# A change to a kernel

A Trainium2 kernel in raw Bass. Each change is traced through the code before it is run; then its result is given, and at the end why.

## The inputs

The reference program's inputs, by name, type and shape:

~~~text
x: float32 [128, 64, 128]
ctx_1024: float32 [128, 64, 128]
mask_1x1xSxS2_if1: int32 [1, 1, 64, 64]
mask_BxS2_if1: int32 [128, 64]
g_xattn: float32 [4]
g_ffn: float32 [4]
L0_xattn_Wq: float32 [128, 128]
L0_xattn_Wk: float32 [128, 128]
L0_xattn_Wv: float32 [128, 128]
L0_xattn_Wp: float32 [128, 128]
L0_xattn_bp: float32 [128]
L0_ffn_ln_gamma: float32 [128]
L0_ffn_ln_beta: float32 [128]
L0_ffn_router_w: float32 [8, 128]
L0_ffn_gate_up_w: float32 [8, 768, 128]
L0_ffn_down_w: float32 [8, 128, 384]
L0_ffn_shared_gate_up_w: float32 [256, 128]
L0_ffn_shared_down_w: float32 [128, 128]
L1_xattn_Wq: float32 [128, 128]
L1_xattn_bq: float32 [128]
L1_xattn_Wk: float32 [128, 128]
L1_xattn_bk: float32 [128]
L1_xattn_Wv: float32 [128, 128]
L1_xattn_bv: float32 [128]
L1_xattn_Wo: float32 [128, 128]
L1_xattn_bo: float32 [128]
L1_ffn_gate_w: float32 [8, 128]
L1_ffn_gate_b: float32 [8]
L1_ffn_rms_w: float32 [8]
L1_ffn_w1: float32 [8, 128, 256]
L1_ffn_b1: float32 [8, 256]
L1_ffn_w2: float32 [8, 256, 128]
L1_ffn_b2: float32 [8, 128]
L2_xattn_w_q: float32 [128, 128]
L2_xattn_w_k: float32 [128, 128]
L2_xattn_w_v: float32 [128, 128]
L2_xattn_w_o: float32 [128, 128]
L2_ffn_weight: float32 [128, 128]
L2_ffn_bias: float32 [128]
L3_xattn_Wq: float32 [16, 128, 8]
L3_xattn_bq: float32 [16, 8]
L3_xattn_Wk: float32 [16, 128, 8]
L3_xattn_bk: float32 [16, 8]
L3_xattn_Wv: float32 [16, 128, 8]
L3_xattn_bv: float32 [16, 8]
L3_xattn_Wo: float32 [128, 128]
L3_xattn_bo: float32 [128]
L3_ffn_router_w: float32 [8, 128]
L3_ffn_w1: float32 [8, 512, 128]
L3_ffn_b1: float32 [8, 512]
L3_ffn_w2: float32 [8, 128, 512]
L3_ffn_b2: float32 [8, 128]
~~~

## The kernel

This version passes the check below. Parts that the changes do not touch are left out, as marked.

~~~python
from contextlib import ExitStack
import numpy as np
import concourse.bass as bass
from concourse import mybir
F32 = mybir.dt.float32
F16 = mybir.dt.float16
BF16 = mybir.dt.bfloat16
F8 = mybir.dt.float8e4
I32 = mybir.dt.int32
ALU = mybir.AluOpType
ACT = mybir.ActivationFunctionType
AX = mybir.AxisListType.X
P = 128
BATCH, SEQ, D = 128, 64, 128
# ... lines 15 to 17 left out
LT = 4
CW = LT * P
CHUNKS = TILES // LT
NP = CHUNKS + 1
# ... lines 22 to 29 left out
GROUPS = {1: [2 * E]}
K0 = 4
N_CONST = 19
N_INIT = 17
# ... lines 34 to 41 stand in the diff
SLOT = 256
NB = 2 * TOK // SLOT + E
XROWS = E * (REGION + SLOT)
YROWS = 2 * TOK + 2 * E * SLOT
# ... lines 46 to 50 left out
def program(nc, a, out):
    xg = nc.dram_tensor("xg", (XROWS, XW), F32, kind="Internal").ap()
    yg = nc.dram_tensor("yg", (YROWS, D), F32, kind="Internal").ap()
    with ExitStack() as ctx:
# ... lines 55 to 59 left out
        def sem(name):
            sems[name] = ctx.enter_context(nc.semaphore(name))
            return sems[name]
        x_sb = sb("x_sb", [P, (TILES + LT) * D])
        work = sb("work", [P, 4096])
        sc = work[:, 0:2048].rearrange("p (b h k) -> p b h k", b=2, h=H)
        pT = work[:, 2048:4096].rearrange("p (b n) -> p b n", b=2)
        hbuf = work[:, 0:2560].rearrange("p (b n) -> p b n", b=5)
# ... lines 68 to 78 stand in the diff
        ctxT = sb("ctxT", [P, 2, CW])
        w_att = sb("w_att", [P, 6, D])
        xn = sb("xn", [P, LT, D])
        xT = sb("xT", [P, 2, CW])
        qT = sb("qT", [P, 2, CW])
        kT = sb("kT", [P, CW])
# ... lines 85 to 88 left out
        gbo = sb("gbo", [P, D])
# ... lines 90 to 92 left out
        ident = sb("ident", [P, P])
# ... lines 94 to 100 left out
        tg = sb("tg", [P, 8])
        st = sb("st", [P, LT, 6])
        mv = sb("mv", [P, LT, 2])
        ve = sb("ve", [P, LT])
        rstd = sb("rstd", [P, LT])
        mhalf = sb("mhalf", [P, LT])
        eps = sb("eps", [P, LT])
# ... lines 108 to 135 left out
        mst = sb("mst", [P, GT, 6])
        mmv = sb("mmv", [P, GT, 2])
        mrstd = sb("mrstd", [P, 2, GT])
# ... lines 139 to 156 left out
        wq16 = sb("wq16", [P, D], BF16)
        bias2 = sb("bias2", [P, D])
# ... lines 159 to 161 left out
        psY = psum("psY", 512)
        psX = psum("psX", 512)
# ... lines 164 to 167 left out
        const_in, x_in, kexp_in = map(sem, ("const_in", "x_in", "kexp_in"))
        ctx_in = [sem("ctx_in0"), sem("ctx_in1")]
        watt_in, wffn_in, mask_in, out_done, x_rest = map(sem, ("watt_in", "wffn_in", "mask_in", "out_done", "x_rest"))
        init, setup, wq_ok, phase_done = map(sem, ("init", "setup", "wq_ok", "phase_done"))
        ln_mv, ln_eps, ln_rstd, ln_xn = map(sem, ("ln_mv", "ln_eps", "ln_rstd", "ln_xn"))
        xt_ps, xt_sb = map(sem, ("xt_ps", "xt_sb"))
        q_ps, q_ev, rope1, kt_ok, v_ok = map(sem, ("q_ps", "q_ev", "rope1", "kt_ok", "v_ok"))
        s_ps, s_max, s_sub, p_ok, t_ps, pt_ok, pv_ps, rd_ok, at_sb = map(
            sem, ("s_ps", "s_max", "s_sub", "p_ok", "t_ps", "pt_ok", "pv_ps", "rd_ok", "at_sb"))
        s_go, ln_d = map(sem, ("s_go", "ln_d"))
        bv_ok, gb_ps, gb_ok, x_b, y_ps, x_up = map(sem, ("bv_ok", "gb_ps", "gb_ok", "x_b", "y_ps", "x_up"))
        m_ok, b2_ps, b2_ok = map(sem, ("m_ok", "b2_ps", "b2_ok"))
        x_g = sem("x_g")
        FF = {}
        for n in (1,):
            FF[n] = {k: sem(f"{k}{n}") for k in ("up_ps", "act_ok", "dn_ps", "g_done", "r_ps", "r_seq", "r_act", "r_exp")}
# ... lines 184 to 204 stand in the diff
            return per * u + plus if i is None else i * (2 * per) + (per * u + plus)
        def barrier(e, n):
            e.drain().then_inc(phase_done, 1)
            e.wait_ge(phase_done, 5 * (n + 1))
        def xs(i, u, t, n=1):
            if i is None:
                return x_sb[:, (u * LT + t) * D:(u * LT + t + n) * D]
            return x_sb[:, bass.ds(i * (2 * CW) + (u * LT + t) * D, n * D)]
# ... lines 213 to 222 left out
        def ahead(u, s, by):
            return u + (s + by) // LT, (s + by) % LT
        def v3(ap, n):
            return ap.rearrange("p (a b) -> p a b", a=n)
        block = ctx.enter_context(nc.Block())
        @block.sync
        def _(sp):
# ... lines 230 to 253 left out
            def attention(lay):
# ... lines 255 to 274 left out
                def masks(i, u):
                    at = slice(u * LT, u * LT + LT) if i is None else bass.ds(sp.snap(i * (2 * LT) + u * LT), LT)
                    sp.wait_ge(m_ok, val(i, u, 1, 1))
                    for b in range(2):
                        src = a["mask_bk"][:, b, at, :]
                        sp.dma_start(m_int[:, b, :, :], src.broadcast_to([P, LT, SEQ])).then_inc(mask_in, 16)
# ... lines 281 to 305 left out
                def turn(i, u):
                    ctx_load(i, u + 3)
                    if lay == 1 and u + 3 < CHUNKS:
                        y_load(i, u + 3)
                    if lay == 2:
                        masks(i, u + 2)
                    spread_k(i, u + 2)
# ... lines 313 to 325 left out
            def experts(lay):
                m = MO[lay]
                sp.wait_ge(m["tab"], 1)
                for x in range(E):
                    row = sp.value_load(padrow[0:1, x:x + 1], min_val=0, max_val=XROWS - SLOT)
# ... lines 331 to 337 left out
                def rows_in(j):
# ... lines 339 to 342 left out
                    row = sp.value_load(table[0:1, j, 0:1], min_val=0, max_val=XROWS - SLOT)
                    sp.dma_start(xin[:, b, :, :], xg[bass.ds(row, SLOT), :].rearrange("(t p) d -> p t d", p=P))                        .then_inc(m[f"xl{b}"], 16)
                for j in range(NB):
                    rows_in(j)
            def results_in():
                m = MO[3]
                for u in range(CHUNKS):
                    if u >= 4:
                        sp.wait_ge(m["c_ok"], u - 3)
                    sp.dma_start(yfin[u % 4], yg[u * 2 * CW:(u + 1) * 2 * CW, :].rearrange("(t p c) d -> p t c d", p=P, c=2))\
                        .then_inc(m[f"yi{u % 4}"], 16)
            attention(0)
            barrier(sp, 0)
            barrier(sp, 1)
            experts(0)
            barrier(sp, 2)
            attention(1)
            barrier(sp, 3)
# ... lines 361 to 371 stand in the diff
            e = pool
            for s in CREDITED:
                e.sem_inc(s, K0)
# ... lines 375 to 397 left out
            def ln(ph, i, u):
                n = val(i, u, 1, ph * NP + 1)
                e.wait_ge(ln_mv, n)
                e.tensor_tensor(ve[:, :], mv[:, :, 1], eps[:, :], ALU.add).then_inc(ln_eps, 1)
                e.wait_ge(ln_eps, n)
                e.tensor_tensor(rstd[:, :], ve[:, :], mhalf[:, :], ALU.pow).then_inc(ln_rstd, 1)
# ... lines 404 to 440 left out
            def attention(lay):
# ... lines 442 to 453 left out
                def turn(i, u):
# ... lines 455 to 463 left out
                turn(None, 0)
                turn(None, 1)
                with e.Fori(0, (CHUNKS - 4) // 2) as i:
                    turn(i, 2)
# ... lines 468 to 473 stand in the diff
                    b = (c % 2) * LT
                    e.wait_ge(m["mv"], c + 1)
                    e.tensor_scalar(mrstd[:, 0, b:b + LT], mmv[:, b:b + LT, 1], EPS, None, ALU.add).then_inc(m["ve"], 1)
                    e.wait_ge(m["ve"], c + 1)
                    e.tensor_tensor(mrstd[:, 1, b:b + LT], mrstd[:, 0, b:b + LT],
                                    mhalf[:, 0:1].broadcast_to([P, LT]), ALU.pow).then_inc(m["rstd"], 1)
                def scatter(k):
                    g, c, t0 = k // 8, k // 4 % 2, 2 * (k % 4)
                    if k % 8 == 0:
                        e.wait_ge(m["seq"], MSTEPS[lay] * (g + 1))
                    for t in range(t0, t0 + 2):
                        e.indirect_dma_start(
                            out=xg, out_offset=bass.IndirectOffsetOnAxis(ap=posi[:, g, c, t:t + 1], axis=0),
                            in_=ring[g % 4][:, t, :], in_offset=None, bounds_check=XROWS - 1)\
                            .then_inc(m[f"sd{g % 4}"], 16)
# ... lines 489 to 513 left out
            def dispatch(lay):
# ... lines 515 to 517 left out
                def norm(g):
# ... lines 519 to 525 left out
                        e.tensor_scalar(mrstd[:, g % 2, :], mmv[:, :, 1], EPS, None, ALU.add).then_inc(m["ve"], 1)
# ... lines 527 to 548 left out
            def feed_forward(lay):
                ln(FFP[lay], None, 0)
                if lay == 1:
                    route1(None, 0)
                with e.Fori(0, CHUNKS // 2) as i:
                    for u in range(2):
                        ln(FFP[lay], i, u + 1)
                        if lay == 1:
                            route1(i, u + 1)
            def results_out(lay):
# ... lines 559 to 568 left out
            attention(0)
            barrier(e, 0)
            dispatch(0)
            barrier(e, 1)
            results_out(0)
            barrier(e, 2)
            attention(1)
# ... lines 576 to 589 stand in the diff
                e.tensor_tensor(y[:, :, 0, :], y[:, :, 0, :], y[:, :, 1, :], ALU.add).then_inc(MO[3]["y2"], 1)
        @block.scalar
        def _(act):
            e = act
# ... lines 594 to 596 left out
            e.activation(tg[:, :], tg[:, :], ACT.Tanh).then_inc(setup, 1)
            def xt(ph, i, u):
                n = val(i, u, 1, ph * NP + 1)
                e.wait_ge(xt_ps, n)
                if i is not None or u >= 2:
# ... lines 602 to 604 left out
                    else:
                        e.wait_ge(FF[1]["up_ps"], val(i, u - 1, sum(GROUPS[1]), K0))
                e.activation(xT[:, u % 2, :], psX[:, :], ACT.Copy).then_inc(xt_sb, 1)
# ... lines 608 to 612 left out
            def k_out(lay, i, u):
# ... lines 614 to 624 left out
            def v_out(lay, i, u):
# ... lines 626 to 640 left out
            def q_out(lay, i, u):
                if i is not None or u >= 2:
                    e.wait_ge(s_ps, val(i, u - 1, LT, K0 + lay * NS))
                kw = {} if lay in (0, 2) else {"bias": vec[:, (8 if lay == 1 else 9):(9 if lay == 1 else 10)]}
                q_use(lay, i, u, QUSES[lay] - 1, qT[:, u % 2, :], scale=ATTN_SCALE, **kw)
            def exps(lay, i, u, s):
                e.wait_ge(s_sub, val(i, u, LT, K0 + lay * NS + s + 1))
                e.activation(sc[:, s % 2], sc[:, s % 2], ACT.Exp).then_inc(p_ok, 1)
            def p_high(lay, i, u, s):
                e.wait_ge(t_ps, val(i, u, LT, K0 + lay * NT + s + 1))
                e.wait_ge(pv_ps, val(i, u, LT, K0 + lay * TILES + s - 1))
                e.activation(pT[:, s % 2, :], psT[:, :], ACT.Copy).then_inc(pt_ok, 1)
            def inverse(lay, i, u):
                e.wait_ge(pv_ps, val(i, u, LT, K0 + lay * TILES + LT))
                e.wait_ge(at_sb, val(i, u, 1, K0 + lay * CHUNKS))
                e.activation(rden[:, :], psY[:, :], ACT.Ln).then_inc(ln_d, 1)
                e.wait_ge(ln_d, val(i, u, 1, lay * CHUNKS + 1))
                e.activation(rden[:, :], rden[:, :], ACT.Exp, scale=-1.0).then_inc(rd_ok, 1)
# ... lines 659 to 666 left out
            def attention(lay):
# ... lines 668 to 678 left out
                def turn(i, u):
                    for s in range(LT):
# ... lines 681 to 688 left out
                        if s == 2:
                            k_out(lay, i, u + 2)
                    inverse(lay, i, u)
                turn(None, 0)
                turn(None, 1)
                with e.Fori(0, (CHUNKS - 4) // 2) as i:
                    turn(i, 2)
# ... lines 696 to 701 stand in the diff
                    e.wait_ge(m["xt_ps"], c + 1)
                    if c >= 1:
                        e.wait_ge(m["r_ps"], c)
                    e.activation(v32[:, :], psX[:, :], ACT.Copy).then_inc(m["xt_sb"], 1)
                def logits_out(c):
                    e.wait_ge(m["r_ps"], c + 1)
                    if c >= 2:
                        e.wait_ge(m["seq"], MSTEPS[lay] * (c // 2 - 1) + 2)
                    b = c % 2 * LT * E
                    e.activation(lgt[:, b:b + LT * E], psX[:, 0:LT * E], ACT.Copy).then_inc(m["lg"], 1)
                def expo(g):
                    e.wait_ge(m["seq"], MSTEPS[lay] * g + 2)
                    e.activation(mlg[:, 1, :], mlg[:, 0, :], ACT.Exp).then_inc(m["exp"], 1)
                def rank_out(g):
                    e.wait_ge(m["rank_ps"], g + 1)
                    if g >= 1:
                        e.wait_ge(m["seq"], MSTEPS[lay] * (g - 1) + 21)
                    e.activation(rnk[:, :], psX[:, GT * E:2 * GT * E], ACT.Copy).then_inc(m["rk"], 1)
# ... lines 720 to 730 left out
                for u in range(CHUNKS + 4):
                    inside = u < CHUNKS
# ... lines 733 to 759 left out
            def feed_forward(lay):
                if lay == 2:
                    return
                ph = FFP[lay]
# ... lines 764 to 816 left out
            def experts(lay):
# ... lines 818 to 827 left out
                def weights_in(j):
# ... lines 829 to 833 left out
                    row = e.value_load(table[0:1, j, 1:2], min_val=0, max_val=(E - 1) * P)
# ... lines 835 to 866 left out
            attention(0)
            barrier(e, 0)
            dispatch(0)
            barrier(e, 1)
            experts(0)
            barrier(e, 2)
            attention(1)
# ... lines 874 to 886 stand in the diff
                e.dma_start(out_t[:, u * LT:(u + 1) * LT, :],
                            x_sb[:, u * CW:(u + 1) * CW].rearrange("p (t d) -> p t d", d=D)).then_inc(out_done, 16)
            e.wait_ge(out_done, 16 * CHUNKS)
        @block.tensor
        def _(pe):
# ... lines 892 to 894 left out
            def ln_t(ph, i, u):
                n = val(i, u, 1, ph * NP + 1)
                e.wait_ge(ln_xn, n)
                if ph in ATT and (i is not None or u >= 4):
                    e.wait_ge(x_up, val(i, u - 4, 1, K0 + ATT.index(ph) * CHUNKS + 1))
                if ph in ATT and i is None and u in (1, 2, 3):
                    e.wait_ge(xt_sb, ph * NP + u)
                if ph not in ATT and (i is not None or u > 0):
                    e.wait_ge(xt_sb, val(i, u, 1, ph * NP))
# ... lines 904 to 910 left out
            def k_proj(lay, i, u):
                e.wait_ge(ctx_in[u % 2], ctx_count(lay, i, u))
                for j, w in enumerate((1, 4) if lay == 0 else (1,)):
                    q_free(lay, i, u, j)
                    e.matmul(psQ[:, :], w_att[:, w, :], ctxT[:, u % 2, :], start=True, stop=True).then_inc(q_ps, 1)
            def v_proj(lay, i, u):
                for j, w in enumerate((2, 5) if lay == 0 else (2,)):
                    q_free(lay, i, u, j + (2 if lay == 0 else 1))
                    for t in range(2 * LT):
                        for par in range(2):
                            m = e.matmul(psQ[64 * par:64 * par + 64, t * SEQ:(t + 1) * SEQ], ctxT[:, u % 2, t * SEQ:(t + 1) * SEQ],
                                         w_att[:, w, 64 * par:64 * par + 64], start=True, stop=True)
                    m.then_inc(q_ps, 1)
            def q_proj(lay, i, u):
                e.wait_ge(xt_sb, val(i, u, 1, ATT[lay] * NP + 1))
                q_free(lay, i, u, QUSES[lay] - 1)
                e.matmul(psQ[:, :], w_att[:, 0, :], xT[:, u % 2, :], start=True, stop=True).then_inc(q_ps, 1)
            def scores(lay, i, u, s):
# ... lines 929 to 951 left out
            def p_turn(lay, i, u, s):
                e.wait_ge(p_ok, val(i, u, LT, lay * NS + s + 1))
                e.wait_ge(pt_ok, val(i, u, LT, lay * NT + s + K0))
                for r in range(PAIRS):
                    m = e.transpose(psT[:, r * P:(r + 1) * P], sc[:, s % 2, 2 * r:2 * r + 2, :].rearrange("p a b -> p (a b)"), ident[:, :])
                m.then_inc(t_ps, 1)
            def weigh(lay, i, u, s):
# ... lines 959 to 984 left out
            def out_proj(lay, i, u):
                e.wait_ge(at_sb, val(i, u, 1, lay * CHUNKS + 1 + K0))
                if i is not None or u + 3 <= CHUNKS:
                    e.wait_ge(xt_sb, val(i, u + 3, 1, ATT[lay] * NP + 1))
                elif u >= 1:
                    e.wait_ge(x_up, val(i, u, 1, lay * CHUNKS + K0))
                for t in range(LT):
                    m = e.matmul(psX[:, t * D:(t + 1) * D], aT[:, t * P:(t + 1) * P], w_att[:, 3, :], start=True, stop=True)
                m.then_inc(y_ps, 1)
            def attention(lay):
# ... lines 995 to 1005 left out
                def turn(i, u):
                    for s in range(LT):
# ... lines 1008 to 1018 left out
                        if s == 3 and (i is not None or u > 0):
                            out_proj(lay, i, u - 1)
                turn(None, 0)
                turn(None, 1)
                with e.Fori(0, (CHUNKS - 4) // 2) as i:
                    turn(i, 2)
                    turn(i, 3)
# ... lines 1026 to 1031 stand in the diff
                    e.wait_ge(m["xn"], c + 1)
                    e.wait_ge(x_up, K0 + lay * CHUNKS + c + 2 if c + 2 <= CHUNKS else K0 + (lay + 1) * CHUNKS)
                    for t in range(LT):
                        mm = e.transpose(psX[:, t * P:(t + 1) * P], ring[c // 2 % 4][:, c % 2 * LT + t, 0:D], ident[:, :])
                    mm.then_inc(m["xt_ps"], 1)
                def route(c):
                    e.wait_ge(m["xt_sb"], c + 1)
                    for t in range(LT):
                        mm = e.matmul(psX[:, t * E:(t + 1) * E], v32[:, t * P:(t + 1) * P], rw[:, 2, :], start=True, stop=True)
                    mm.then_inc(m["r_ps"], 1)
                def rank(g):
                    e.wait_ge(m["seq"], MSTEPS[lay] * g + 18)
# ... lines 1044 to 1061 left out
                for u in range(CHUNKS + 4):
                    inside = u < CHUNKS
# ... lines 1064 to 1102 left out
            def dispatch(lay):
                m = MO[lay]
                def turn_x(g, c):
                    n = 2 * g + c
                    if c == 0:
                        e.wait_ge(m["xn"], g + 1)
                    if n >= 1:
                        e.wait_ge(m["xt_sb"], n)
                    for t in range(LT):
                        mm = e.transpose(psX[:, t * P:(t + 1) * P], gio[:, g % 2, c * LT + t, 0:D], ident[:, :])
                    mm.then_inc(m["xt_ps"], 1)
# ... lines 1114 to 1161 left out
            def experts(lay):
                m, n = MO[lay], HB[lay]
                def turn_x(j):
                    b = j % WBUF
                    e.wait_ge(m[f"xl{b}"], 16 * (j // WBUF + 1))
                    if j >= 1:
                        e.wait_ge(m["t_sb"], j)
                    for t in range(2):
                        mm = e.transpose(psX[:, t * P:(t + 1) * P], xin[:, b, t, 0:D], ident[:, :])
                    mm.then_inc(m["t_ps"], 1)
# ... lines 1172 to 1194 left out
                def down(j):
                    b, w = j % 2, wg[:, j % WBUF, :]
                    e.wait_ge(m["h_ok" if lay == 0 else "act_ok"], j + 1)
                    if j >= 1:
                        e.wait_ge(m["y_ok" if lay == 0 else "b_ok"], j)
# ... lines 1200 to 1206 left out
                turn_x(0)
                for j in range(NB):
                    if j + 1 < NB:
                        turn_x(j + 1)
                    up(j)
                    if j >= 1:
                        down(j - 1)
# ... lines 1214 to 1234 stand in the diff
                    if hb == 0:
                        e.wait_ge(xt_sb, val(i, u, 1, ph * NP + 1))
                    e.wait_ge(f["act_ok"], val(i, u, nb, K0 + hb - 3))
                    e.matmul(psU[n % 4], w_ffn[:, hb * P:(hb + 1) * P], xT[:, u % 2, :], start=True, stop=True)\
                        .then_inc(f["up_ps"], 1)
                def down(i, u, hb):
                    n = u * nb + hb
                    y = psG[u % 2]
                    if hb == 0:
                        e.wait_ge(f["g_done"], val(i, u, 1, K0 - 1))
                    e.wait_ge(f["act_ok"], val(i, u, nb, K0 + hb + 1))
# ... lines 1246 to 1251 left out
                e.matmul(psY[:, 0:D], ones[:, :], b2[:, :], start=True, stop=True).then_inc(b2_ps, 1)
# ... lines 1253 to 1271 left out
            barrier(e, 1)
            experts(0)
            barrier(e, 2)
            attention(1)
# ... lines 1276 to 1289 stand in the diff
            e.wait_ge(init, N_INIT)
            e.wait_ge(const_in, 16 * N_CONST)
            e.wait_ge(x_in, 16)
            e.tensor_copy(ident16[:, :], ident[:, :])
# ... lines 1294 to 1296 left out
            e.tensor_scalar(w, w, 448.0, -448.0, ALU.min, ALU.max).then_inc(wq_ok, 1)
            e.wait_ge(wq_ok, 1)
            e.tensor_scalar(wq8[:, 0, :], w, 0.5, None, ALU.mult, saturate=False)
            e.tensor_scalar(half, w, 16.0, -16.0, ALU.min, ALU.max)
            e.tensor_tensor(big, w, w, ALU.mult).then_inc(wq_ok, 1)
            e.wait_ge(wq_ok, 2)
            e.tensor_scalar(wq8[:, 1, :], half, 1.0, None, ALU.mult, saturate=False)
            e.tensor_scalar(big, big, 256.0, None, ALU.is_gt).then_inc(wq_ok, 1)
            e.wait_ge(wq_ok, 3)
            e.tensor_scalar(full, wq8[:, 0, :], 2.0, None, ALU.mult).then_inc(wq_ok, 1)
# ... lines 1307 to 1313 left out
            def ln(ph, i, u):
                ln_stats(i, u)
                ln_apply(ph, i, u)
            def ln_stats(i, u):
                for t in range(LT):
                    m = e.bn_stats(st[:, t, :], xs(i, u, t))
                e.drain()
                for t in range(LT):
                    m = e.bn_aggr(mv[:, t, :], st[:, t, :])
                m.then_inc(ln_mv, 1)
            def ln_apply(ph, i, u):
                n = val(i, u, 1, ph * NP + 1)
                e.wait_ge(ln_rstd, n)
                e.wait_ge(ln_mv, n)
                if i is not None or ph * NP + u > 0:
                    e.wait_ge(xt_ps, val(i, u, 1, ph * NP))
                for t in range(LT):
                    m = e.tensor_scalar(xn[:, t, :], xs(i, u, t), mv[:, t, 0:1], rstd[:, t:t + 1], ALU.subtract, ALU.mult)
                m.then_inc(ln_xn, 1)
            def over_keys(col):
                return col.rearrange("p (a b) -> p a b", b=1).broadcast_to([P, H, SEQ])
            def shift(lay, i, u, s):
                n = val(i, u, LT, lay * NS + s + 1)
                e.wait_ge(s_ps, val(i, u, LT, K0 + lay * NS + s + 1))
                e.wait_ge(t_ps, val(i, u, LT, K0 + lay * NT + s - 1))
                src = v3(psS[:, :], H)
                e.tensor_reduce(mx[:, :], src, AX, ALU.max).then_inc(s_max, 1)
                e.wait_ge(s_max, n)
                e.tensor_tensor(sc[:, s % 2], src, over_keys(mx[:, :]), ALU.subtract).then_inc(s_sub, 1)
            def normalise(lay, i, u):
                e.wait_ge(rd_ok, val(i, u, 1, lay * CHUNKS + 1))
                e.wait_ge(y_ps, val(i, u, 1, K0 + lay * CHUNKS))
                e.tensor_tensor(aT[:, :], psO[:, :], rden[:, :], ALU.mult).then_inc(at_sb, 1)
            def x_update(lay, i, u):
                e.wait_ge(y_ps, val(i, u, 1, K0 + lay * CHUNKS + 1))
                if lay != 2:
                    e.wait_ge(x_b, val(i, u, 1, (lay - lay // 3) * CHUNKS + 1))
                e.scalar_tensor_tensor(xs(i, u, 0, LT), psX[:, :], tg[:, lay:lay + 1], xs(i, u, 0, LT),
                                       ALU.mult, ALU.add).then_inc(x_up, 1)
            def masks(i, u):
                e.wait_ge(mask_in, val(i, u, 32, 32))
                e.tensor_scalar(negm[:, u % 2], m_int[:, :, :, :], 0.0, -NEG, ALU.is_equal, ALU.mult).then_inc(m_ok, 1)
# ... lines 1356 to 1365 left out
            def attention(lay):
# ... lines 1367 to 1378 left out
                def turn(i, u):
# ... lines 1380 to 1395 left out
                    normalise(lay, i, u)
                turn(None, 0)
                turn(None, 1)
                with e.Fori(0, (CHUNKS - 4) // 2) as i:
                    turn(i, 2)
                    turn(i, 3)
                turn(None, CHUNKS - 2)
# ... lines 1403 to 1408 stand in the diff
                    return mlg[:, k, :].rearrange("p (t x) -> p t x", t=GT)
                def over8(c):
                    return c.rearrange("p (a b) -> p a b", b=1).broadcast_to([P, GT, E])
                def col(k):
                    return over8(mcol[:, k, :])
                def row(k):
                    return rbc[:, k:k + 1, :].broadcast_to([P, GT, E])
                def steps(g, first):
                    k = [MSTEPS[lay] * g + first]
                    def step(fn, *args):
                        e.wait_ge(m["seq"], k[0])
                        fn(*args).then_inc(m["seq"], 1)
                        k[0] += 1
                    return step
                def stats(c):
# ... lines 1424 to 1432 left out
                def apply(c):
# ... lines 1434 to 1502 left out
                for u in range(CHUNKS + 5):
                    odd = u % 2 == 1 and u >= 5
                    done = u % 2 == 0 and u >= 6
                    ga, gb, gn = (u - 5) // 2, (u - 6) // 2, (u - 4) // 2
                    inside = u < CHUNKS
# ... lines 1508 to 1548 left out
            def dispatch(lay):
# ... lines 1550 to 1554 left out
                def row(k):
                    return rbc[:, k:k + 1, :].broadcast_to([P, GT, E])
                def stats(g):
                    for t in range(GT):
                        e.bn_stats(mst[:, t, :], xs(None, 2 * g, t))
                    e.drain()
                    for t in range(GT):
                        mm = e.bn_aggr(mmv[:, t, :], mst[:, t, :])
                    mm.then_inc(m["mv"], 1)
                def apply(g):
# ... lines 1565 to 1606 left out
                    e.tensor_tensor(mask16[:, :, :], msel[:, g, 0, :, :], msel[:, g, 1, :, :], ALU.add).then_inc(m["seq"], 1)
                    k[0] += 1
                    e.wait_ge(m["seq"], k[0])
                    e.tensor_reduce(mcol[:, 8, :], mask16[:, :, :].rearrange("p t x -> p x t"), AX, ALU.add).then_inc(m["seq"], 1)
                    k[0] += 1
                    e.wait_ge(m["seq"], k[0])
                    e.tensor_tensor(macc[:, lay // 3, (g + 1) % 2, :], macc[:, lay // 3, g % 2, :], mcol[:, 8, :], ALU.add).then_inc(m["seq"], 1)
# ... lines 1614 to 1707 left out
            def experts(lay):
# ... lines 1709 to 1724 left out
                    e.tensor_tensor(flag, xin[:, b, :, D], eb[:, 1, j:j + 1].broadcast_to([P, 2]), ALU.is_equal).then_inc(m["row"], 1)
                    e.wait_ge(m["row"], 4 * j + 1)
                    e.tensor_tensor(yidx[:, b, :], xin[:, b, :, D + 1], flag, ALU.subtract).then_inc(m["row"], 1)
                    e.tensor_tensor(part, xin[:, b, :, D + 2], flag, ALU.mult).then_inc(m["row"], 1)
                    e.wait_ge(m["row"], 4 * j + 3)
                    e.tensor_tensor(ygate[:, b, :], xin[:, b, :, D + 3], part, ALU.add).then_inc(m["row"], 1)
# ... lines 1731 to 1753 left out
            def gating(i, u, part):
# ... lines 1755 to 1775 left out
                if part == 2:
# ... lines 1777 to 1779 left out
                    step(e.tensor_scalar_add, rs[:, 6, :], rs[:, 5, :], 1e-6)
                    step(e.reciprocal, rs[:, 7, :], rs[:, 6, :])
                    step(e.tensor_tensor, rs[:, 7, :], rs[:, 7, :], rs[:, 5, :], ALU.mult)
                    step(e.tensor_scalar, ng[:, u % 2, :], rs[:, 7, :], tg[:, 5:6], None, ALU.mult)
# ... lines 1784 to 1815 stand in the diff
                    e.wait_ge(f["r_seq"], val(i, u, RSTEPS[1], RSTEPS[1]))
                    for t in range(LT):
                        m = e.scalar_tensor_tensor(xs(i, u, t), gbo[:, :], ng[:, u % 2, t:t + 1], xs(i, u, t), ALU.mult, ALU.add)
                    m.then_inc(x_g, 1)
                    e.wait_ge(x_g, val(i, u, 1, 1))
                    e.wait_ge(f["dn_ps"], val(i, u, nb, K0 + nb))
                    e.wait_ge(f["g_done"], val(i, u, 1, K0))
# ... lines 1823 to 1840 left out
            barrier(e, 1)
            experts(0)
            barrier(e, 2)
            attention(1)
# ... lines 1845 to 1859 stand in the diff
    import concourse.bacc as bacc
    from concourse.bass_utils import run_bass_kernel_spmd
    def arr(name):
        return np.asarray(inputs[name])
# ... lines 1864 to 1939 left out
~~~

## The check

Each version is built for the chip and then run in the instruction-level simulator with its race detector on. The run must end, and the outputs must be finite and agree with the reference within bounds. A version can fail by a data race, a semaphore race, a deadlock, NaN or inf, wrong values, a read of memory that it has not written, or a refusal by the build. The simulator fills memory that was never written with NaN and refuses most reads of bytes that still belong to an earlier tile.

## Change 1, to the kernel above

~~~diff
--- before.py
+++ after.py
@@ -34,8 +34,8 @@
 RSTEPS = {1: 13}
 REXP = {1: (7,)}
 QUSES = [5, 3, 3, 3]
-ATT = [0, 1, 3, 5]
-FFP = {1: 2, 2: 4}
+ATT = [0, 1, 3, 4]
+FFP = {1: 2}
 GT = 8
 NG = TILES // GT
 REGION = TOK + 256
@@ -68,11 +68,12 @@
         sg = work[:, 2560:3584].rearrange("p (b n) -> p b n", b=2)
         acc = work[:, 3584:4096].rearrange("p (t d) -> p t d", t=LT)
         wqs = work[:, 0:512].rearrange("p (a d) -> p a d", a=4)
-        xq8 = work[:, 0:128].bitcast(F8)
-        xq16 = work[:, 128:640].bitcast(BF16).rearrange("p (b n) -> p b n", b=2)
-        y16 = work[:, 640:896].bitcast(F16)
         kexp = sb("kexp", [P, 2, PAIRS, CW])
         w_ffn = sb("w_ffn", [P, 4096])
+        xnq = w_ffn[:, 0:512].rearrange("p (t d) -> p t d", t=LT)
+        xq8 = w_ffn[:, 512:640].bitcast(F8)
+        xq16 = w_ffn[:, 640:896].bitcast(BF16)
+        y16 = w_ffn[:, 896:1152].bitcast(F16)
         wg = w_ffn[:, 0:WBUF * 1156].rearrange("p (b n) -> p b n", b=WBUF)
         mh = work[:, 0:2048].rearrange("p (b n) -> p b n", b=2)
         msg = work[:, 2048:3584].rearrange("p (b n) -> p b n", b=2)
@@ -184,21 +185,21 @@
         MO = {}
         for n in (0, 3):
             MO[n] = {k: sem(f"m_{k}{n}") for k in (
-                "mv", "ve", "rstd", "xn", "xt_ps", "xt_sb", "r_ps", "seq", "exp", "rank_ps", "sc_done",
+                "mv", "ve", "rstd", "xn", "xt_ps", "xt_sb", "r_ps", "seq", "exp", "rank_ps",
                 "cnt_ps", "tab", "t_ps", "t_sb", "up_ps", "act_ok", "h_ok", "dn_ps", "y_ok",
-                "row", "y2", "b_ok", "c_ok", "lg", "rk", "nrm")}
+                "row", "y2", "c_ok") + (("sc_done",) if n == 0 else ("lg", "rk", "b_ok"))}
             for k in range(WBUF):
                 MO[n][f"xl{k}"] = sem(f"m_xl{k}_{n}")
                 MO[n][f"wl{k}"] = sem(f"m_wl{k}_{n}")
                 MO[n][f"ys{k}"] = sem(f"m_ys{k}_{n}")
-            for k in range(4):
-                MO[n][f"sd{k}"] = sem(f"m_sd{k}_{n}")
+            for k in range(2 if n == 0 else 4):
                 MO[n][f"yi{k}"] = sem(f"m_yi{k}_{n}")
+        for k in range(4):
+            MO[3][f"sd{k}"] = sem(f"m_sd{k}_3")
         su_ps, su_act, su_h, sd_ps, su_x = map(sem, ("su_ps", "su_act", "su_h", "sd_ps", "su_x"))
         zero_done, pad_done = map(sem, ("zero_done", "pad_done"))
-        q8_ok, q16_ok, f_ps, f16_ok, fb_ok, x_f = map(sem, ("q8_ok", "q16_ok", "f_ps", "f16_ok", "fb_ok", "x_f"))
-        CREDITED = [pt_ok, s_sub, t_ps, pv_ps, at_sb, y_ps, x_up, s_ps,
-                    f_ps, f16_ok, fb_ok, q16_ok, x_f]
+        FQ = {k: sem(f"f2_{k}") for k in ("mv", "ve", "rstd", "xn", "t_ps", "go8", "q8", "go16", "q16", "y_ps", "y16", "gb", "b", "x")}
+        CREDITED = [pt_ok, s_sub, t_ps, pv_ps, at_sb, y_ps, x_up, s_ps]
         for n in FF:
             CREDITED += [FF[n][k] for k in ("dn_ps", "g_done", "act_ok", "up_ps")]
         def val(i, u, per, plus):
@@ -361,11 +362,10 @@
             barrier(sp, 4)
             attention(2)
             barrier(sp, 5)
+            attention(3)
             barrier(sp, 6)
-            attention(3)
+            experts(3)
             barrier(sp, 7)
-            experts(3)
-            barrier(sp, 8)
             results_in()
         @block.gpsimd
         def _(pool):
@@ -468,6 +468,35 @@
                     turn(i, 3)
                 turn(None, CHUNKS - 2)
                 turn(None, CHUNKS - 1)
+            def attention_quantised(lay):
+                def norm(i, u):
+                    b = (u % 2) * LT
+                    e.wait_ge(FQ["mv"], val(i, u, 1, -1))
+                    e.tensor_tensor(mrstd[:, 0, b:b + LT], mmv[:, b:b + LT, 1], eps[:, :], ALU.add).then_inc(FQ["ve"], 1)
+                    e.wait_ge(FQ["ve"], val(i, u, 1, -1))
+                    e.tensor_tensor(mrstd[:, 1, b:b + LT], mrstd[:, 0, b:b + LT], mhalf[:, :], ALU.pow).then_inc(FQ["rstd"], 1)
+                def bias(i, u):
+                    e.wait_ge(FQ["xn"], val(i, u, 1, -2))
+                    e.tensor_tensor(v3(xs(i, u - 3, 0, LT), LT), v3(xs(i, u - 3, 0, LT), LT),
+                                    gbo[:, :].rearrange("p (a d) -> p a d", a=1).broadcast_to([P, LT, D]), ALU.add)\
+                        .then_inc(FQ["b"], 1)
+                def turn(i, u):
+                    if u + 2 <= CHUNKS:
+                        ln(ATT[lay], i, u + 2)
+                    if 2 <= u < CHUNKS + 2:
+                        norm(i, u)
+                    if 3 <= u < CHUNKS + 3:
+                        bias(i, u)
+                ln(ATT[lay], None, 0)
+                ln(ATT[lay], None, 1)
+                e.wait_ge(FQ["gb"], 1)
+                for u in range(4):
+                    turn(None, u)
+                with e.Fori(0, (CHUNKS - 6) // 2) as i:
+                    turn(i, 4)
+                    turn(i, 5)
+                for u in range(CHUNKS - 2, CHUNKS + 3):
+                    turn(None, u)
             def attention_routed(lay):
                 m = MO[lay]
                 def norm(c):
@@ -576,14 +605,12 @@
             barrier(e, 3)
             feed_forward(1)
             barrier(e, 4)
-            attention(2)
+            attention_quantised(2)
             barrier(e, 5)
-            feed_forward(2)
+            attention_routed(3)
             barrier(e, 6)
-            attention_routed(3)
+            results_out(3)
             barrier(e, 7)
-            results_out(3)
-            barrier(e, 8)
             for u in range(CHUNKS):
                 y = yfin[u % 4]
                 e.wait_ge(MO[3][f"yi{u % 4}"], 16 * (u // 4 + 1))
@@ -696,6 +723,56 @@
                     turn(i, 3)
                 turn(None, CHUNKS - 2)
                 turn(None, CHUNKS - 1)
+            def attention_quantised(lay):
+                def to16(i, u):
+                    e.wait_ge(FQ["q8"], val(i, u, 1, -2))
+                    if u >= 4:
+                        e.wait_ge(FQ["y_ps"], val(i, u, 1, -3))
+                    e.sem_inc(FQ["go16"], 1)
+                    e.activation(xq16[:, :], xq8[:, :], ACT.Copy).then_inc(FQ["q16"], 1)
+                def y_out(i, u):
+                    e.wait_ge(FQ["y_ps"], val(i, u, 1, -2))
+                    if u >= 4:
+                        e.wait_ge(FQ["x"], val(i, u, 1, -3))
+                    e.activation(y16[:, :], psX[:, :], ACT.Copy).then_inc(FQ["y16"], 1)
+                e.preload_act_table_set("natural_log_exp_and_others")
+                k_out(lay, None, 0)
+                v_out(lay, None, 0)
+                xt(ATT[lay], None, 0)
+                q_out(lay, None, 0)
+                k_out(lay, None, 1)
+                xt(ATT[lay], None, 1)
+                exps(lay, None, 0, 0)
+                exps(lay, None, 0, 1)
+                p_high(lay, None, 0, 0)
+                def turn(i, u):
+                    inside = u < CHUNKS
+                    quantised = 3 <= u < CHUNKS + 3
+                    for s in range(LT):
+                        if s == 1 and inside:
+                            q_out(lay, i, u + 1)
+                        if s == 3 and quantised:
+                            y_out(i, u)
+                        if s == 3 and u + 2 <= CHUNKS:
+                            xt(ATT[lay], i, u + 2)
+                        if inside:
+                            p_high(lay, i, *ahead(u, s, 1))
+                            exps(lay, i, *ahead(u, s, 2))
+                        if s == 0 and inside:
+                            v_out(lay, i, u + 1)
+                        if s == 2 and quantised:
+                            to16(i, u)
+                        if s == 2 and inside:
+                            k_out(lay, i, u + 2)
+                    if inside:
+                        inverse(lay, i, u)
+                for u in range(4):
+                    turn(None, u)
+                with e.Fori(0, (CHUNKS - 6) // 2) as i:
+                    turn(i, 4)
+                    turn(i, 5)
+                for u in range(CHUNKS - 2, CHUNKS + 3):
+                    turn(None, u)
             def attention_routed(lay):
                 m = MO[lay]
                 def turned(c):
@@ -874,13 +951,12 @@
             barrier(e, 3)
             feed_forward(1)
             barrier(e, 4)
-            attention(2)
+            attention_quantised(2)
             barrier(e, 5)
+            attention_routed(3)
             barrier(e, 6)
-            attention_routed(3)
+            experts(3)
             barrier(e, 7)
-            experts(3)
-            barrier(e, 8)
             out_t = out.rearrange("(t p) d -> p t d", p=P)
             for u in range(CHUNKS):
                 e.wait_ge(MO[3]["c_ok"], u + 1)
@@ -1026,6 +1102,61 @@
                 turn(None, CHUNKS - 2)
                 turn(None, CHUNKS - 1)
                 out_proj(lay, None, CHUNKS - 1)
+            def attention_quantised(lay):
+                def turn_x(i, u):
+                    e.wait_ge(FQ["xn"], val(i, u, 1, -2))
+                    e.wait_ge(x_up, val(i, min(u, CHUNKS + 1), 1, K0 + lay * CHUNKS - 1))
+                    for t in range(LT):
+                        m = e.transpose(psX[:, t * P:(t + 1) * P], xnq[:, t, :], ident[:, :])
+                    m.then_inc(FQ["t_ps"], 1)
+                def linear(i, u):
+                    e.wait_ge(FQ["q16"], val(i, u, 1, -2))
+                    for t in range(LT):
+                        m = e.matmul(psX[:, t * D:(t + 1) * D], xq16[:, t * P:(t + 1) * P], wq16[:, :], start=True, stop=True)
+                    m.then_inc(FQ["y_ps"], 1)
+                e.wait_ge(wq_ok, 8)
+                e.wait_ge(watt_in, 16 * (lay + 1))
+                k_proj(lay, None, 0)
+                v_proj(lay, None, 0)
+                ln_t(ATT[lay], None, 0)
+                q_proj(lay, None, 0)
+                k_proj(lay, None, 1)
+                ln_t(ATT[lay], None, 1)
+                scores(lay, None, 0, 0)
+                scores(lay, None, 0, 1)
+                p_turn(lay, None, 0, 0)
+                def turn(i, u):
+                    inside = u < CHUNKS
+                    quantised = 3 <= u < CHUNKS + 3
+                    for s in range(LT):
+                        if inside:
+                            scores(lay, i, *ahead(u, s, 2))
+                        if s == 1 and inside:
+                            q_proj(lay, i, u + 1)
+                        if s == 1 and quantised:
+                            turn_x(i, u)
+                        if s == 3 and quantised:
+                            e.wait_ge(FQ["y16"], val(i, u, 1, -2))
+                        if s == 3 and u + 2 <= CHUNKS:
+                            ln_t(ATT[lay], i, u + 2)
+                        if inside:
+                            p_turn(lay, i, *ahead(u, s, 1))
+                            weigh(lay, i, u, s)
+                        if s == 0 and inside:
+                            v_proj(lay, i, u + 1)
+                        if s == 2 and quantised:
+                            linear(i, u)
+                        if s == 2 and inside:
+                            k_proj(lay, i, u + 2)
+                        if s == 3 and 0 < u <= CHUNKS:
+                            out_proj(lay, i, u - 1)
+                for u in range(4):
+                    turn(None, u)
+                with e.Fori(0, (CHUNKS - 6) // 2) as i:
+                    turn(i, 4)
+                    turn(i, 5)
+                for u in range(CHUNKS - 2, CHUNKS + 3):
+                    turn(None, u)
             def attention_routed(lay):
                 m = MO[lay]
                 def turn_x(c):
@@ -1214,21 +1345,6 @@
                 down(NB - 1)
             def feed_forward(lay):
                 ph = FFP[lay]
-                if lay == 2:
-                    e.wait_ge(wq_ok, 8)
-                    def quant_out(i, u):
-                        e.wait_ge(q16_ok, val(i, u, 1, 1 + K0))
-                        e.wait_ge(f16_ok, val(i, u, 1, K0))
-                        for t in range(LT):
-                            m = e.matmul(psY[:, t * D:(t + 1) * D], xq16[:, u % 2, t * P:(t + 1) * P], wq16[:, :],
-                                         start=True, stop=True)
-                        m.then_inc(f_ps, 1)
-                    ln_t(ph, None, 0)
-                    with e.Fori(0, CHUNKS // 2) as i:
-                        for u in range(2):
-                            quant_out(i, u)
-                            ln_t(ph, i, u + 1)
-                    return
                 f, nb = FF[1], sum(GROUPS[1])
                 def up(i, u, hb):
                     n = u * nb + hb
@@ -1276,14 +1392,12 @@
             barrier(e, 3)
             feed_forward(1)
             barrier(e, 4)
-            attention(2)
+            attention_quantised(2)
             barrier(e, 5)
-            feed_forward(2)
+            attention_routed(3)
             barrier(e, 6)
-            attention_routed(3)
+            experts(3)
             barrier(e, 7)
-            experts(3)
-            barrier(e, 8)
         @block.vector
         def _(dve):
             e = dve
@@ -1403,6 +1517,76 @@
                 turn(None, CHUNKS - 1)
                 x_update(lay, None, CHUNKS - 2)
                 x_update(lay, None, CHUNKS - 1)
+            def attention_quantised(lay):
+                def stats(i, u):
+                    b = u % 2 * LT
+                    e.wait_ge(x_up, val(i, u, 1, K0 + lay * CHUNKS - 1))
+                    e.sem_inc(FQ["go8"], 1)
+                    for t in range(LT):
+                        e.bn_stats(mst[:, b + t, :], xs(i, u - 2, t))
+                    e.drain()
+                    for t in range(LT):
+                        m = e.bn_aggr(mmv[:, b + t, :], mst[:, b + t, :])
+                    m.then_inc(FQ["mv"], 1)
+                def apply(i, u):
+                    b = u % 2 * LT
+                    e.wait_ge(FQ["rstd"], val(i, u, 1, -1))
+                    e.wait_ge(FQ["mv"], val(i, u, 1, -1))
+                    if u >= 3:
+                        e.wait_ge(FQ["t_ps"], val(i, u, 1, -2))
+                    for t in range(LT):
+                        m = e.tensor_scalar(xnq[:, t, :], xs(i, u - 2, t), mmv[:, b + t, 0:1], mrstd[:, 1, b + t:b + t + 1],
+                                            ALU.subtract, ALU.mult)
+                    m.then_inc(FQ["xn"], 1)
+                def to8(i, u):
+                    e.wait_ge(FQ["t_ps"], val(i, u, 1, -2))
+                    if u >= 4:
+                        e.wait_ge(FQ["q16"], val(i, u, 1, -3))
+                    e.sem_inc(FQ["go8"], 1)
+                    e.tensor_scalar(xq8[:, :], psX[:, :], 240.0, -240.0, ALU.min, ALU.max, saturate=False).then_inc(FQ["q8"], 1)
+                def update(i, u):
+                    e.wait_ge(FQ["y16"], val(i, u, 1, -3))
+                    e.wait_ge(FQ["b"], val(i, u, 1, -3))
+                    e.scalar_tensor_tensor(xs(i, u - 4, 0, LT), y16[:, :], tg[:, 6:7], xs(i, u - 4, 0, LT),
+                                           ALU.mult, ALU.add).then_inc(FQ["x"], 1)
+                masks(None, 0)
+                e.tensor_scalar(gbo[:, :], bias2[:, :], tg[:, 6:7], None, ALU.mult).then_inc(FQ["gb"], 1)
+                ln(ATT[lay], None, 0)
+                ln(ATT[lay], None, 1)
+                for s in range(2):
+                    shift(lay, None, 0, s)
+                def turn(i, u):
+                    inside = u < CHUNKS
+                    for s in range(LT):
+                        if inside:
+                            shift(lay, i, *ahead(u, s, 2))
+                        if s == 0:
+                            if 2 <= u < CHUNKS + 2:
+                                x_update(lay, i, u - 2)
+                            if inside:
+                                masks(i, u + 1)
+                            if 4 <= u < CHUNKS + 4:
+                                update(i, u)
+                        if s == 1:
+                            if u + 2 <= CHUNKS:
+                                ln_stats(i, u + 2)
+                            if 2 <= u < CHUNKS + 2:
+                                stats(i, u)
+                            if 3 <= u < CHUNKS + 3:
+                                to8(i, u)
+                        if s == 2 and u + 2 <= CHUNKS:
+                            ln_apply(ATT[lay], i, u + 2)
+                        if s == 3 and 2 <= u < CHUNKS + 2:
+                            apply(i, u)
+                    if inside:
+                        normalise(lay, i, u)
+                for u in range(4):
+                    turn(None, u)
+                with e.Fori(0, (CHUNKS - 6) // 2) as i:
+                    turn(i, 4)
+                    turn(i, 5)
+                for u in range(CHUNKS - 2, CHUNKS + 4):
+                    turn(None, u)
             def attention_routed(lay):
                 m = MO[lay]
                 def per8(k):
@@ -1784,32 +1968,6 @@
                     assert k[0] == total
             def feed_forward(lay):
                 ph = FFP[lay]
-                if lay == 2:
-                    def quantise(i, u):
-                        if i is not None or u >= 2:
-                            e.wait_ge(f_ps, val(i, u - 1, 1, K0))
-                        e.wait_ge(xt_ps, val(i, u, 1, ph * NP + 1))
-                        e.tensor_scalar(kT[:, :], psX[:, :], 240.0, -240.0, ALU.min, ALU.max).then_inc(xt_sb, 1)
-                        e.drain()
-                        e.tensor_copy(xq8[:, :], kT[:, :], saturate=False)
-                        e.drain()
-                        e.tensor_copy(xq16[:, u % 2, :], xq8[:, :]).then_inc(q16_ok, 1)
-                    ln(ph, None, 0)
-                    quantise(None, 0)
-                    with e.Fori(0, CHUNKS // 2) as i:
-                        for u in range(2):
-                            ln_stats(i, u + 1)
-                            e.wait_ge(f_ps, val(i, u, 1, 1 + K0))
-                            e.tensor_copy(y16[:, :], psY[:, :]).then_inc(f16_ok, 1)
-                            e.wait_ge(f16_ok, val(i, u, 1, 1 + K0))
-                            e.tensor_tensor(acc[:, :, :], v3(y16[:, :], LT), bias2[:, :].rearrange("p (a b) -> p a b", a=1)
-                                            .broadcast_to([P, LT, D]), ALU.add).then_inc(fb_ok, 1)
-                            e.wait_ge(fb_ok, val(i, u, 1, 1 + K0))
-                            e.scalar_tensor_tensor(xs(i, u, 0, LT), acc[:, :, :].rearrange("p a b -> p (a b)"),
-                                                   tg[:, 6:7], xs(i, u, 0, LT), ALU.mult, ALU.add).then_inc(x_f, 1)
-                            ln_apply(ph, i, u + 1)
-                            quantise(i, u + 1)
-                    return
                 f, nb = FF[1], sum(GROUPS[1])
                 def combine1(i, u):
                     y = psG[u % 2]
@@ -1845,15 +2003,13 @@
             barrier(e, 3)
             feed_forward(1)
             barrier(e, 4)
-            attention(2)
+            attention_quantised(2)
             barrier(e, 5)
-            feed_forward(2)
-            barrier(e, 6)
             attention_routed(3)
             block_table(3)
+            barrier(e, 6)
+            experts(3)
             barrier(e, 7)
-            experts(3)
-            barrier(e, 8)
             for u in range(CHUNKS):
                 combine_out(u)
 def kernel(**inputs):
~~~

### Trace

1. The hunks, in order.
- Constants: `ATT = [0, 1, 3, 4]`, `FFP = {1: 2}`.
- Buffers: `xq8`, `xq16`, `y16` move to `w_ffn`, where with a new `xnq` they take columns 0:1152; `xq16` loses its second buffer.
- Semaphores: `MO` is trimmed, the `q8_ok`/`f_ps` family goes, `FQ` (14 names) arrives, `CREDITED` shrinks.
- SP: barriers renumbered.
- Pool: `attention_quantised` with `norm` and `bias`.
- ACT: `to16`, `y_out`. PE: `turn_x`, `linear`, both through `psX`.
- DVE: `stats`, `apply`, `to8`, `update`. The old lay 2 feed-forward goes from PE and DVE.

2. Barriers. On each engine the tail must be 4, attention 2, 5, attention 3, 6, experts or results, 7. SP, Pool, ACT, PE and DVE all read so; DVE keeps `block_table(3)` before 6. No `barrier(..., 8)` remains, and the wait is `5 * (n + 1)`. The counts agree.

3. Phase counts. CHUNKS is 16, NP is 17. Phases are 0, 1, 2, 3, 4 without a gap. The new attention does ln 0 and 1, then `u + 2 <= CHUNKS` for u = 0..14, which gives 2..16: 17 in all. The loop runs (16-6)/2 = 5 times, covering u = 4..13; the traced conditions for u = 4 and 5 hold up to 12 and 13. Pool, ACT, PE and DVE have the same guard.

4. Sizes and semaphore budget. `xq8` is 128 words = 512 fp8; `xq16` and `y16` are 256 words = 512 two-byte elements each; `xnq` is 512 words. They are disjoint. At WBUF = 3, which `WBUF * 1156` within 4096 permits, MO falls from 94 to 76 names; six old names go and 14 come, so the total falls. Whether a hidden line still names `nrm`, or `sc_done` of layer 3, cannot be read.

5. Can `w_ffn` scratch collide with weights? Feed-forward 1 reads it before barrier 4; `wg` is used in `experts(3)`, after barrier 5. A prefetch during SP's `attention(2)` would sit in left-out lines; nothing printed shows one, and the old layer 2 used no `w_ffn`.

6. `psX` has four uses. PE turn u issues `turn_x(u)` at s=1, `linear(u)` at s=2, `ln_t(u+2)` and `out_proj(u-1)` at s=3.
- `turn_x(3)` waits `x_up` >= base + 2, and `x_update(1)` is the second. The last `out_proj` before it is `out_proj(1)`, so the bank is free. At u=17 `min(17,17)-1` = 16, and at 18 also 16; DVE makes exactly 16 updates (u = 2..17).
- `linear(u)` waits `q16` >= u-2; `to16` follows `q8`, and `to8` read `psX`.
- `ln_t(u+2)` comes after the `y16` wait at u-2, so ACT's read is over.
- `out_proj(u-1)` waits `xt_sb` of chunk u+2 up to u=14. At u=15 it waits `x_up` 14, and the `y16` wait before it covers `linear(15)`. At u=16 it needs `x_up` 15, from `x_update(14)` at DVE turn 16.
- Early turns: `ln_t(4)` at turn 2 waits `x_up` 1, after `out_proj(0)`; `ln_t(2)` and `ln_t(3)` wait `xt_sb`.
No two engines meet in the bank.

7. Single buffers.
- `xnq`: `apply(u)` waits `t_ps` >= u-2, which is `turn_x(u)`, the reader of the old contents. `turn_x(u+1)` waits `xn` >= u-1, which is `apply(u)`.
- `xq8`: `to8(u)` waits `q16` >= u-3, meaning `to16(u-1)`.
- `xq16`: `to16(u)` waits `y_ps` >= u-3, meaning `linear(u-1)`.
- `y16`: `y_out(u)` waits `x` >= u-3, meaning `update(u)`, which reads the result of turn u-1. Its own wait is `y16` >= u-3. All pairs match, at u=3 (no predecessor) too.

8. `mmv` and `mrstd` alternate at columns 0 and 4. `stats(u+2)` overwrites `mmv` after `apply(u)`, which waited `rstd` and so Pool's read. `norm(u+2)` waits `mv` u+1, posted behind `apply(u)` on DVE, a strict FIFO. The bn pair has a `drain`, and `apply` waits `mv`. The Trainium skill warns that the DVE flush alone does not cover a read-after-write; these waits do.

9. `x_sb` order. Chunk c: `x_update(c)` at DVE turn c+2, then `stats` behind its `x_up` wait, `apply` at c+2. Pool `bias(u=c+3)` waits `xn` >= c+1, which is `apply(c+2)`. `update(u=c+4)` waits `b` >= c+1, which is that bias. Last: u=19 updates chunk 15, with `y16` and `b` at 16; ACT and Pool run u = 3..18, sixteen each.

10. Deadlock. Turn u=8: DVE s=0 needs `out_proj(6)` of PE turn 7 and `y_out(7)` of ACT turn 7. DVE `to8(8)` needs `turn_x(8)`, behind PE's scores and `q_proj(9)`; these need ACT's `v_out(9)` at s=0, fed by DVE's shift at s=0. ACT at s=2 does `p_high(8,3)` and `exps(9,0)` before `to16(8)`: PE issues both scores and `p_turn` before `linear(8)`, and DVE's shift (9,0) stands before `ln_apply`. `y_out(8)` at ACT s=3 needs `linear(8)` and `update(8)`, both earlier. `xt` follows, feeding `out_proj(7)`. Pool `norm(8)` follows `ln(10)`, both fed at DVE s=1 before `apply(8)`. No cycle appears. Tail turns 16..19 only remove work.

11. Is `masks` complete? `masks(None, 0)` plus u+1 for u = 0..15 gives 17. SP's `masks(i, u + 2)` waits `m_ok` >= u+3, which implies one increment from elsewhere; its source is in left-out lines. If the old DVE attention's preamble held it for layer 2, this version would hang. The same hidden region leaves open which extra Pool or DVE work layer 2 had; the bias step is excluded by `if lay != 2` for `x_b`.

12. Operands. `turn_x` feeds fp32 transposes, `linear` bf16 by bf16 into fp32 `psX`. DVE reads one PSUM input and writes fp8 in SBUF, as setup does with `saturate=False`. Pool touches no PSUM. `go8` and `go16` are incremented and never awaited in print, so no wait can be met falsely.

13. Values. Old: x + g*(fp16(y)+bias). New: x + g*bias, then + g*y16. `gbo` is written by DVE before `gb`, and Pool waits `gb`. The direct clip-and-cast to fp8 yields what the copy through `kT` did. Whether layer 3 rebuilds `gbo` is hidden; its gate and bias differ per layer, so a rebuild is expected.

14. Weighing. No printed line yields a fault. The riskiest access is `turn_x` writing `psX` after `out_proj`, closed by the `x_up` wait with `min(u, CHUNKS + 1)`. The residue is the hidden `m_ok` credit, hidden semaphore names, and a hidden `w_ffn` load. The forecast is that the version passes.

Verdict before the run: it passes the check (chance of passing: 80 in 100).

### Result

The version passed the check. It also gave the right result on a Trainium2 chip.

## Why change 1 passed

A near version failed with a data race:

~~~text
RaceCondition: Single-core race (core 0)
READ(x_sb) without proper synchronization with prior op WRITE(x_sb) which is DVE instruction #2891, but this READ is only synchronized with DVE instructions through #2885.
Prior Instruction I-27669 : DVE TensorScalarPtr wait:S[y_ps]>=51 out=[dt.float32@x_sb_set+7168:[[8704, 128], [1, 512]]] in=[dt.float32@psX_set:[[512, 128], [1, 512]], dt.float32@tg_set+2:[[8, 128], [1, 1]], dt.float32@x_sb_set+7168:[[8704, 128], [1, 512]]] op0=AluOpType.mult reverse0=False op1=AluOpType.add reverse1=False apply_transpose=False is_tensor_scalar_addr=False is_scalar_tensor_tensor=True is_tensor_tensor_scan=False negate_second_output=False  update:S[x_up]++1
[cut]
~~~

From that version to this one:

~~~diff
--- before.py
+++ after.py
@@ -1521,6 +1521,6 @@
                 def stats(i, u):
                     b = u % 2 * LT
-                    if u >= 4:
-                        e.wait_ge(FQ["xn"], val(i, u, 1, -3))
+                    e.wait_ge(x_up, val(i, u, 1, K0 + lay * CHUNKS - 1))
+                    e.sem_inc(FQ["go8"], 1)
                     for t in range(LT):
                         e.bn_stats(mst[:, b + t, :], xs(i, u - 2, t))
~~~

The easiest place to break is the DVE hand-over from `x_update(lay, i, u - 2)` to `stats(i, u)`, which reads the same chunk. Both run on one engine. By the Trainium skill's VectorE page, the pipeline flush does not make a same-engine read-after-write safe. `e.wait_ge(x_up, val(i, u, 1, K0 + lay * CHUNKS - 1))` orders it. At u=16 it asks for 16+4+32-1 = 51, and `x_update` of chunk 14 raises `x_up` to 36+15 = 51.

The near version had only the `FQ["xn"]` wait there, which says nothing of that write. Its message names a DVE write with `wait:S[y_ps]>=51` at `x_sb_set+7168`. That is 14*512, chunk 14, written in turn 16. The message does not name the reader; likely it is the `bn_stats` of `stats` at u=16.

The code suggests why earlier turns escaped. While `inside` holds, `shift` at s=1 stands between the two and waits `s_max` from a later DVE instruction. From u=16 `shift` is gone, and only `update(i, u)` is left, whose `y16` and `b` waits do not cover the write. The other hand-overs carry waits of their own: `xn` before `bias`, `b` and `y16` before `update`.

The trace in hindsight. The forecast was right. Step 9 decided it: "then `stats` behind its `x_up` wait", the very line the near version lacked. It did not notice that the tail turns drop `shift`, and with it every other cover (the `drain` in `ln_stats`, which also stands before `stats`, ends after u=14); step 10 says merely that they "only remove work". Step 14 ranked `turn_x` on `psX` as riskiest, not this read.

Step 4 is false in "MO falls from 94 to 76 names". With WBUF = 3, the old count is 2*(27+9+8) = 88; 76 is right. The net change is still a fall, of 12+6-14 = 4.

Steps 4, 5, 11 and 13 left doubts on left-out lines: hidden names, a `w_ffn` load, the `m_ok` credit, the `gbo` rebuild. The pass and the correct chip result settle these for this version. Step 13's "differ per layer" was a guess.

To carry over. When a software pipeline gets tail turns that skip some stages, check every same-engine write and read of one buffer on DVE, ACT or Pool there for a wait or an explicit drain that covers the write, since a skipped stage may have been what ordered them.
